# A change to a kernel

A Trainium2 kernel in raw Bass. Each change is traced through the code before it is run; then its result is given, and at the end why.

## The inputs

The reference program's inputs, by name, type and shape:

~~~text
L0_attn_hidden_states: float32 [8, 512, 128]
L0_attn_attention_mask: float32 [4, 128]
L0_attn_rel_embeddings: float32 [64, 128]
L0_attn_Wq: float32 [128, 128]
L0_attn_bq: float32 [128]
L0_attn_Wk: float32 [128, 128]
L0_attn_bk: float32 [128]
L0_attn_Wv: float32 [128, 128]
L0_attn_bv: float32 [128]
L0_attn_Wo: float32 [128, 128]
L0_attn_bo: float32 [128]
L0_attn_ln_scale: float32 [128]
L0_attn_ln_bias: float32 [128]
L0_ffn_weight: float32 [128, 128]
L1_attn_Wz_f: float32 [128, 128]
L1_attn_bz_f: float32 [128]
L1_attn_Wh_f: float32 [128, 128]
L1_attn_bh_f: float32 [128]
L1_attn_Wz_b: float32 [128, 128]
L1_attn_bz_b: float32 [128]
L1_attn_Wh_b: float32 [128, 128]
L1_attn_bh_b: float32 [128]
L1_attn_W_out: float32 [256, 128]
L1_attn_b_out: float32 [128]
L1_ffn_w_router: float32 [128, 8]
L1_ffn_wi: float32 [8, 128, 512]
L1_ffn_wo: float32 [8, 512, 128]
L2_attn_context: float32 [2, 256, 96]
L2_attn_Wq: float32 [128, 1024]
L2_attn_Wk: float32 [96, 1024]
L2_attn_Wv: float32 [96, 1024]
L2_attn_Wout: float32 [1024, 128]
L2_attn_bout: float32 [128]
L2_ffn_W_r: float32 [128, 128]
L2_ffn_W_k: float32 [128, 128]
L2_ffn_W_v: float32 [128, 128]
L2_ffn_mu_r: float32 [128]
L2_ffn_mu_k: float32 [128]
L3_attn_qkv_w: float32 [384, 128]
L3_attn_qkv_b: float32 [384]
L3_attn_kn_g: float32 [8]
L3_attn_kn_b: float32 [8]
L3_attn_vn_g: float32 [8]
L3_attn_vn_b: float32 [8]
L3_attn_temperature: float32 [16, 1, 1]
L3_attn_attn_bias: float32 [16, 8, 8]
L3_attn_p1_w: float32 [128, 128]
L3_attn_p1_b: float32 [128]
L3_attn_p2_w: float32 [128, 128]
L3_attn_p2_b: float32 [128]
L3_ffn_norm_g: float32 [128]
L3_ffn_norm_b: float32 [128]
L3_ffn_slot_g: float32 [128]
L3_ffn_slot_b: float32 [128]
L3_ffn_scale: float32 [1]
L3_ffn_slot_embeds: float32 [16, 64, 128]
L3_ffn_Wg: float32 [16, 128, 256]
L3_ffn_bg: float32 [16, 256]
L3_ffn_Wu: float32 [16, 128, 256]
L3_ffn_bu: float32 [16, 256]
L3_ffn_Wd: float32 [16, 256, 128]
L3_ffn_bd: float32 [16, 128]
~~~

## The kernel

This version passes the check below. Parts that the changes do not touch are left out, as marked.

~~~python
import numpy as np
from contextlib import ExitStack
import concourse.bass as bass
from concourse import mybir
F32 = mybir.dt.float32
F32R = mybir.dt.float32r
BF = mybir.dt.bfloat16
ACT = mybir.ActivationFunctionType
ALU = mybir.AluOpType
AX = mybir.AxisListType
NB, NT, NH = 8, 32, 16
SEQ = 512
NBH = NB * NH
SLOTS = 6
ROW = 4 * 256 + 4 * 192
BACK_D = 960
BACK = BACK_D + 4 * 192
# ... lines 18 to 31 left out
def constants():
    c = {}
    c["ident"] = np.eye(128, dtype=np.float32)
# ... lines 35 to 63 left out
class Engine:
    def __init__(self, handle, own):
        self.e, self.own, self.n, self.seen = handle, own, 0, {}
    def wait_ge(self, sem, value):
        if value > self.seen.get(sem.name, 0):
            self.seen[sem.name] = value
            self.e.wait_ge(sem, value)
# ... lines 71 to 75 left out
class Arena:
    def __init__(self, nc, ar, at):
        self.nc, self.ar, self.at, self.top, self.n = nc, ar, at, 0, 0
# ... lines 79 to 84 left out
    def take(self, *dims, rows=128):
        n = int(np.prod(dims))
        ap = self.ar[0:rows, self.top:self.top + n]
        self.top += -(-n // 8) * 8
        assert self.top <= self.ar.shape[1], self.top
        return self.view(ap, dims)
# ... lines 91 to 144 left out
def program(nc, a, out):
    ctx = ExitStack()
    with ctx:
        def sem(name):
            return ctx.enter_context(nc.semaphore(name))
# ... lines 150 to 156 left out
        ident = sb("ident", [128, 128])
        NMV = sb("NMV", [128, NT, 2])
        ar_at = -(-nc.sbuf_base // 32) * 32
        AR = sb("AR", [128, 40700])
        XNr = nc.alloc_sbuf_tensor_at("XNr", [128, NT, 128], F32R, offset=xn_at)
        XTr = nc.alloc_sbuf_tensor_at("XTr", [128, NT * 128], F32R, offset=xt_at)
        PS = ctx.enter_context(nc.psum_tensor("PS", [128, 8, 512], F32))
        scr = nc.dram_tensor("scr", [SLOTS, 128 * ROW], F32, kind="Internal").ap()
        qsc = nc.dram_tensor("qsc", [2 * QSZ], BF, kind="Internal").ap()
        pgd = nc.dram_tensor("pgd", [128, 3, 256], BF, kind="Internal").ap()
        own = {k: sem("own_" + k) for k in ("pe", "dv", "ac", "po", "sp")}
        ld_id, ld_x, ld_pos = sem("ld_id"), sem("ld_x"), sem("ld_pos")
        ld = [sem(f"ld{k}") for k in range(4)]
        n_v, n_q, n_y, n_xd, n_xp, n_tr, n_xt = (sem("n_" + k) for k in ("v", "q", "y", "xd", "xp", "tr", "xt"))
# ... lines 171 to 175 left out
            if not known:
                stats(dv, mv[:, sl, :], t["st"][:, sl, :], X[:, sl, :])
            dv.settle()
            ts(dv, t["v"][:, sl], mv[:, sl, 1], 1e-5, None, ALU.add).then_inc(n_v, 1)
        def norm_scale(dv, L, t, c, pool, known):
            sl = slice(8 * c, 8 * c + 8)
            mv = NMV if known else t["mv"]
            dv.wait_ge(n_v, 4 * L + c + 1)
            dv.wait_ge(n_q, 4 * L + c + 1)
            newton(dv, t["y"][:, sl], t["v"][:, sl], t["tmp"][:, sl]).then_inc(n_y, 1)
            dv.wait_ge(n_y, 4 * L + c + 1)
            for i in range(8 * c, 8 * c + 8):
                if i % 8 not in pool:
                    ins = ts(dv, XN[:, i, :], X[:, i, :], mv[:, i, 0:1], t["y"][:, i:i + 1], ALU.subtract, ALU.mult)
            ins.then_inc(n_xd, 1)
        def norm_dv(dv, L, t, pool, known):
            for c in range(5):
                if c < 4:
                    norm_stats(dv, L, t, c, known)
                if c:
                    norm_scale(dv, L, t, c - 1, pool, known)
        def norm_po(po, L, t, pool, known):
            mv = NMV if known else t["mv"]
            for c in range(4):
                po.wait_ge(n_y, 4 * L + c + 1)
                for i in range(8 * c, 8 * c + 8):
                    if i % 8 in pool:
                        ts(po, XN[:, i, :], X[:, i, :], mv[:, i, 0:1], t["y"][:, i:i + 1], ALU.subtract, ALU.mult).then_inc(n_xp, 1)
        def norm_root(ac, L, t, c):
            sl = slice(8 * c, 8 * c + 8)
            ac.wait_ge(n_v, 4 * L + c + 1)
            act(ac, t["tmp"][:, sl], t["v"][:, sl], ACT.Sqrt).then_inc(n_q, 1)
        def norm_ac(ac, L, t):
            for c in range(4):
                norm_root(ac, L, t, c)
        def norm_xt1(ac, L, k, bank):
            ac.wait_ge(n_tr, 8 * L + k + 1)
            copy(ac, XT[:, k * 512:k * 512 + 512], PS[:, bank, :]).then_inc(n_xt, 1)
        def norm_xt(ac, L):
            for k in range(8):
                norm_xt1(ac, L, k, k)
        def norm_tr(pe, L, k, pooled, bank):
            pe.wait_ge(n_xd, 4 * L + k // 2 + 1)
            pe.wait_ge(n_xp, pooled)
            for j in range(4):
                ins = pe.e.transpose(PS[:, bank, j * 128:j * 128 + 128], XN[:, 4 * k + j, :], ident[:, :])
            ins.then_inc(n_tr, 1)
        def norm_pe(pe, L, n_pool):
            for k in range(8):
                norm_tr(pe, L, k, n_pool(k // 2), k)
        def tr(pe, out, in_):
            k = in_.shape[0]
            return pe.e.transpose(out, in_, ident[0:k, 0:k])
        A0 = Arena(nc, AR, ar_at)
        ptb = A0.take(5, 4, 512)
        wq, wk, wv, wo, sw = (A0.take(128) for _ in range(5))
        skm = A0.take(2, 2, 64)
        lnsc, lnb, bvt, bot = (A0.take(128) for _ in range(4))
        colb, pat, mask16, far, gdif = A0.take(2), A0.take(3), A0.take(16), A0.take(2), A0.take(1)
        relT, oh, bkt = ptb[:, 0, 0, 0:64], ptb[0:64, 0, 1, 0:258], ptb[0:64, 0, 2, 0:128]
        posk, PGF, PGR = ptb[0:64, 1, 0, 0:128], ptb[:, 1, 1, 0:256], ptb[:, 1, 2, 0:256]
        PGS = ptb[:, 1, 3, 0:384].bitcast(BF).rearrange("p (a s) -> p a s", a=3)
        zero = flat(ptb[:, 2, :, :])
        PGO = A0.take16(2, 16, 128)
        OPN = 3
        OP = [[A0.take16(4, 512) for _ in range(3)] for _ in range(OPN)]
        SEL, SELD = A0.take(2, 16, 4), A0.take(2, 16)
        XF = A0.take(3, 512)
        PARTS = [A0.take16(3, 512) for _ in range(3)]
        VA = [A0.take(4, 16, 9) for _ in range(2)]
        GG = [A0.take(ROW) for _ in range(3)]
        GC = [g[:, 0:1024].rearrange("p (f c) -> p f c", c=256) for g in GG]
        GD = [g[:, 1024:1792].rearrange("p (f c) -> p f c", c=192) for g in GG]
        XNf = XN[:, :, :].rearrange("p a b -> p (a b)")
        CD = [A0.take(BACK), XNf[:, 0:BACK], XNf[:, BACK:2 * BACK]]
        OS = XNf[:, 2 * BACK:2 * BACK + 512]
        G0A = [A0.take(2, 4, 16), XNf[:, 2 * BACK + 512:2 * BACK + 640].rearrange("p (x q h) -> p x q h", x=2, q=4)]
        PBN = 3
        PB = [A0.take(512) for _ in range(PBN)]
        TMP = [A0.take(4, 3, 64) for _ in range(2)]
# ... lines 256 to 261 stand in the diff
        nst4 = A0.take(4, 6)
        lst, lmv, ly, lv, ltmp = A0.take(4, 6), A0.take(4, 2), A0.take(4), A0.take(4), A0.take(4)
        NT0 = dict(st=flat(PB[0].rearrange("p (a b) -> p a b", b=1))[:, 0:192].rearrange("p (a b) -> p a b", b=6),
                   mv=PB[1][:, 0:64].rearrange("p (a b) -> p a b", b=2),
                   y=PB[2][:, 0:32], v=PB[2][:, 64:96], tmp=PB[2][:, 128:160])
# ... lines 267 to 274 stand in the diff
        m_mm, m_ac, m_dv, sp_a, sp_p = (sem("l0_" + k) for k in ("m_mm", "m_ac", "m_dv", "sp_a", "sp_p"))
        tn_v, tn_q, tn_n, t1_ok = (sem("l0_" + k) for k in ("tn_v", "tn_q", "tn_n", "t1"))
        qw = [sem(f"l0_qw{k}") for k in range(2)]
        opl = [sem(f"l0_opl{k}") for k in range(OPN)]
        wr = [sem(f"l0_wr{k}") for k in range(3)]
        rd = [sem(f"l0_rd{k}") for k in range(3)]
        STEPS0 = 4 * NBH + 20
        LAST = [30] * NB + [20]
        def small(u):
            b, r = divmod(u, 64)
            uses = []
            if b + 1 < NB and b < NB:
                uses += [(k, b + 1, 0) for k, at in (("q", 1), ("k", 3), ("far", 5), ("g0", 7), ("v", 20)) if r == at]
            if b < NB and r in (26, 42, 58):
                uses.append(("heads", b, (r - 26) // 16))
            if b >= 1:
                uses += [(k, b - 1, 3 if k == "heads" else 0)
                         for k, at in (("heads", 10), ("ct", 12), ("mo", 14), ("sw", 15)) if r == at]
            return uses
        order = [(k, 0, 0) for k in ("q", "k", "far", "g0", "v")]
        for u in range(STEPS0):
            order += small(u)
        number, emptied, n_ac, n_dv = {}, [], 0, 0
        for i, use in enumerate(order):
            number[use] = i
            if use[0] in ("q", "k", "far", "g0", "ct"):
                n_ac += 1
                emptied.append((m_ac, n_ac))
            else:
                n_dv += 1
                emptied.append((m_dv, n_dv))
        def loaded(en, G):
            en.wait_ge(opl[G % OPN], 96 * (G // OPN + 1))
        def l0_pe(pe):
            pe.wait_ge(ld_id, 16)
            pe.wait_ge(ld_pos, 64)
            mm(pe, PS[0:64, 7, 0:128], relT, wk, True, True).then_inc(set_mm, 1)
            pe.wait_ge(set_dv, 1)
            mm(pe, PS[:, 6, 0:256], posk, oh[:, 0:256], True, True)
            mm(pe, PS[:, 6, 256:258], posk, oh[:, 256:258], True, True).then_inc(set_mm, 1)
            def bank(use):
                i = number[use]
                if i:
                    pe.wait_ge(*emptied[i - 1])
                return PS[:, B_M, :]
            def small_mm(use):
                what, b, g = use
                ps = bank(use)
                if what in ("q", "k"):
                    ins = mm(pe, ps, wq if what == "q" else wk, XT[:, b * SEQ:b * SEQ + SEQ], True, True)
                elif what == "far":
                    pe.wait_ge(*emptied[number["q", b, 0]])
                    pe.wait_ge(*emptied[number["k", b, 0]])
                    pe.wait_ge(sel_ok, 1)
                    mm(pe, ps[0:64, :], SEL[:, 0].rearrange("p a b -> p (a b)"), XF[:, 0, :], True, False)
                    ins = mm(pe, ps[0:64, :], SEL[:, 1].rearrange("p a b -> p (a b)"), XF[:, 1, :], False, True)
                elif what == "g0":
                    pe.wait_ge(*emptied[number["k", b, 0]])
                    for x in range(2):
                        for q in range(4):
                            ins = mm(pe, ps[:, 64 * x + 16 * q:64 * x + 16 * q + 16], XF[:, x, q * 128:q * 128 + 128], SELD[:, x],
                                     True, True)
                elif what == "v":
                    for q in range(4):
                        i = b * 4 + q
                        ins = mm(pe, ps[:, q * 128:q * 128 + 128], XT[:, i * 128:i * 128 + 128], wv, True, True)
                elif what == "heads":
                    pe.wait_ge(os_c, 4 * b + g + 1)
                    for q in range(4):
                        ins = tr(pe, ps[:, q * 128:q * 128 + 128], OS[:, q * 128:q * 128 + 128])
                elif what == "ct":
                    pe.wait_ge(*emptied[number["heads", b, 3]])
                    for q in range(4):
                        ins = tr(pe, ps[:, q * 128:q * 128 + 128], CT[:, q, :, :, :].rearrange("p g h d -> p (g h d)"))
                elif what == "mo":
                    pe.wait_ge(*emptied[number["ct", b, 0]])
                    for q in range(4):
                        i = b * 4 + q
                        mm(pe, ps[:, q * 128:q * 128 + 128], CTT[:, q * 128:q * 128 + 128], wo, True, False)
                        ins = mm(pe, ps[:, q * 128:q * 128 + 128], XT[:, i * 128:i * 128 + 128], ident[:, :], False, True)
                else:
                    pe.wait_ge(sgn, 1)
                    for q in range(4):
                        i = b * 4 + q
                        ins = mm(pe, ps[:, q * 128:q * 128 + 128], XT[:, i * 128:i * 128 + 128], sw, True, True)
                ins.then_inc(m_mm, 1)
            def g_of(n, x):
                G, hh = divmod(n, 4)
                loaded(pe, G)
                pe.wait_ge(g_o, 2 * n + x)
                for q in range(4):
# ... lines 366 to 392 stand in the diff
                T = PS[:, 3 + v % 2, :]
                pe.wait_ge(s_ex, v + 1)
                if v >= 2:
                    pe.wait_ge(to_a, v - 1)
                for jb in range(4):
                    ins = tr(pe, T[:, jb * 128:jb * 128 + 128], PB[v % PBN][:, jb * 128:jb * 128 + 128])
                ins.then_inc(t_mm, 1)
            def pv(G, jb):
                b, g = divmod(G, 4)
                OB = PS[:, B_PV, :]
                if jb == 0:
                    pe.wait_ge(to_a, 16 * G + 16)
                    pe.wait_ge(*emptied[number["v", b, 0]])
                    if G:
                        pe.wait_ge(os_c, G)
                for hh in range(4):
                    ins = mm(pe, OB[32 * hh:32 * hh + 9, :], VA[b % 2][:, jb, g * 4 + hh, :], ptb[:, (4 * G + hh) % 5, jb, :],
                             jb == 0, jb == 3)
                if jb == 3:
                    ins.then_inc(pv_mm, 1)
            norm_tr(pe, 0, 0, 1, 0)
            norm_tr(pe, 0, 1, 1, 1)
            pe.wait_ge(ld[0], 12 * 16)
            pe.wait_ge(set_dv, 4)
            pe.wait_ge(n_xt, 1)
            for what in ("q", "k", "far", "g0", "v"):
                small_mm((what, 0, 0))
            for k in range(2, 8):
                if k >= 4:
                    pe.wait_ge(n_xt, k - 3)
                norm_tr(pe, 0, k, k // 2 + 1, k % 4)
            pe.wait_ge(pg_r, 12 * 16)
            pe.wait_ge(dv_init, GG_0)
            for n in range(4):
                g_of(n, 0)
                g_of(n, 1)
            pe.wait_ge(n_xt, 8)
            for u in range(STEPS0):
                n, ib = divmod(u, 4)
                for use in small(u):
                    small_mm(use)
# ... lines 434 to 445 stand in the diff
            dv.wait_ge(set_mm, 1)
            tt(dv, posk, PS[0:64, 7, 0:128], bkt, ALU.add).then_inc(set_dv, 1)
            for k in range(3):
                dv.e.memset(GG[k], 0.0).then_inc(dv_init, 1)
            dv.wait_ge(set_mm, 2)
            dv.e.tensor_copy(PGF[:, 0:128], PS[:, 6, 0:128]).then_inc(set_dv, 1)
            ts(dv, PGF[:, 128:256], PS[:, 6, 128:256], SC, None, ALU.mult).then_inc(set_dv, 1)
            dv.e.tensor_copy(far, PS[:, 6, 256:258]).then_inc(set_dv, 1)
            dv.wait_ge(set_ac, 1)
            dv.wait_ge(set_dv, 4)
            tt(dv, PGR, PGF, PGS[:, 0], ALU.subtract).then_inc(set_dv, 1)
            dv.e.memset(PS[:, B_PV, :], 0.0).then_inc(dv_init, 1)
            dv.wait_ge(ld_x, 16)
            norm_stats(dv, 0, NT0, 0, False)
            dv.wait_ge(set_dv, 5)
            dv.wait_ge(set_ac, 2)
            tt(dv, PGS[:, 2], PGR, PGS[:, 1], ALU.subtract).then_inc(set_dv, 1)
            dv.wait_ge(ld[0], 12 * 16)
            ts(dv, colb[:, 0:1], colb[:, 0:1], SC, None, ALU.mult).then_inc(set_dv, 1)
            norm_scale(dv, 0, NT0, 0, (7,), False)
            norm_stats(dv, 0, NT0, 1, False)
            dv.step(dv.e.memset(SEL, 0.0))
            dv.settle()
            for x in range(2):
                for y in range(2):
                    dv.step(ts(dv, SEL[:, x, :, 2 * x + y], mask16, far[:, y:y + 1], None, ALU.mult))
            dv.step(tt(dv, gdif, far[:, 0:1], far[:, 1:2], ALU.subtract))
            dv.settle()
            dv.step(ts(dv, SEL[:, 1], SEL[:, 1], SC, None, ALU.mult))
            dv.step(ts(dv, SELD[:, 0], mask16, gdif, None, ALU.mult))
            dv.settle()
            ts(dv, SELD[:, 1], SELD[:, 0], SC, None, ALU.mult).then_inc(sel_ok, 1)
            def pattern(k):
                dv.wait_ge(dv_init, PT_0)
                for x in range(3):
                    ts(dv, flat(OP[k][x]), zero, pat[:, x:x + 1], None, ALU.add).then_inc(op_init, 1)
            norm_scale(dv, 0, NT0, 1, (7,), False)
            norm_stats(dv, 0, NT0, 2, False)
            pattern(0)
            norm_scale(dv, 0, NT0, 2, (7,), False)
            norm_stats(dv, 0, NT0, 3, False)
            pattern(1)
            norm_scale(dv, 0, NT0, 3, (7,), False)
            pattern(2)
            def v_out(b):
                dv.wait_ge(m_mm, number["v", b, 0] + 1)
                dv.wait_ge(po_init, VA_0)
                if b >= 2:
                    dv.wait_ge(pv_mm, 4 * (b - 1))
                tt(dv, VA[b % 2][:, :, :, 0:8], PS[:, B_M, :].rearrange("p (q h d) -> p q h d", q=4, h=16),
                   bc(bvt.rearrange("p (h d) -> p h d", h=16).unsqueeze(1), [128, 4, 16, 8]), ALU.add).then_inc(m_dv, 1)
            def g_out(n, x):
                dv.wait_ge(g_mm, 2 * n + x + 1)
                dv.wait_ge(p_cr, 3 * n + 1)
                dv.wait_ge(dv_init, GG_0)
                if n >= 3:
                    dv.wait_ge(wr[n % 3], 16 * (n // 3))
                dst = GC[n % 3][:, :, 64:192] if x == 0 else GD[n % 3][:, :, 0:128]
                step = TMP[n % 2][:, :, x:x + 2, :].rearrange("p f a c -> p f (a c)")
                tt(dv, dst, quarters(PS[:, B_G, :]), step, ALU.add).then_inc(g_o, 1)
            def add(v):
                n, ib = divmod(v, 4)
                S = PS[:, v % 3, :]
                lo, hi = max(0, 128 * ib - 64), min(512, 128 * ib + 192)
                o = 64 - 128 * ib
                dv.wait_ge(s_mm, v + 1)
                dv.wait_ge(rd[n % 3], 16 * (n // 3 + 1))
                tt(dv, S[:, lo:hi], S[:, lo:hi], CD[n % 3][:, 256 * ib + lo + o:256 * ib + hi + o], ALU.add).then_inc(s_ad, 1)
                dv.wait_ge(s_ad, v + 1)
                if v >= 8:
                    dv.wait_ge(s_ex, v - 7)
                minus_max(dv, MX[:, v % 8:v % 8 + 1], S).then_inc(s_mx, 1)
            def heads_out(b, g):
                ps = PS[:, B_M, :].rearrange("p (q h r) -> p q h r", q=4, h=4)
                dv.wait_ge(m_mm, number["heads", b, g] + 1)
                dv.settle()
                dv.step(dv.e.reciprocal(RD, ps[:, :, :, 8]))
                dv.settle()
                if b and g == 0:
                    dv.wait_ge(m_mm, number["ct", b - 1, 0] + 1)
# ... lines 526 to 554 left out
            for u in range(STEPS0 + 1):
                n, ib = divmod(u, 4)
                b, r = divmod(u, 64)
                if 0 <= u - 1 < 4 * NBH:
                    add(u - 1)
                if ib in (1, 3) and n + 4 < NBH:
                    g_out(n + 4, ib // 2)
# ... lines 562 to 570 left out
        def l0_ac(ac):
# ... lines 572 to 586 left out
                elif what == "far":
                    copy(ac, XF[0:64, 2, :], ps[0:64, :]).then_inc(m_ac, 1)
                else:
                    act(ac, XF[:, k, :], ps, ACT.Identity, bias=colb[:, k:k + 1], scale=1.0 if k else SC).then_inc(m_ac, 1)
            def split_ac(b, k, half):
                n = 64 if k == 2 else 128
                P, x, tmp = PARTS[k][0:n], XF[0:n, k, :], XR[0:n]
                if half == 0:
                    ac.wait_ge(*emptied[number[("q", "k", "far")[k], b, 0]])
                    if b:
                        ac.wait_ge(qw[(b - 1) % 2], 208 * ((b - 1) // 2 + 1))
                    copy(ac, P[:, 0], x).then_inc(sp_a, 1)
                else:
                    ac.wait_ge(sp_p, 6 * b + 2 * k + 1)
                    copy(ac, P[:, 1], tmp).then_inc(sp_a, 1)
            def exp(v):
                ac.wait_ge(s_mx, v + 1)
                if v >= PBN:
                    ac.wait_ge(t_mm, v - PBN + 1)
                act(ac, PB[v % PBN], PS[:, v % 3, :], ACT.Exp, bias=MX[:, v % 8:v % 8 + 1]).then_inc(s_ex, 1)
            def p_out(v):
                n, ib = divmod(v, 4)
                ac.wait_ge(t_mm, v + 1)
                if n >= 5:
                    ac.wait_ge(pv_mm, (n - 5) // 4 + 1)
                copy(ac, ptb[:, n % 5, :, ib * 128:ib * 128 + 128], quarters(PS[:, 3 + v % 2, :])).then_inc(to_a, 1)
            def os_out(G):
                ac.wait_ge(pv_mm, G + 1)
                if G:
                    ac.wait_ge(m_mm, number["heads", (G - 1) // 4, (G - 1) % 4] + 1)
                copy(ac, OS, PS[:, B_PV, :]).then_inc(os_c, 1)
            def ct_out(b):
                ac.wait_ge(m_mm, number["ct", b, 0] + 1)
                ac.wait_ge(t1_ok, b)
                copy(ac, CTT, PS[:, B_M, :]).then_inc(m_ac, 1)
            xf_out("q", 0)
            xf_out("k", 0)
            split_ac(0, 0, 0)
            norm_root(ac, 0, NT0, 1)
            xf_out("far", 0)
            split_ac(0, 0, 1)
            xf_out("g0", 0)
            split_ac(0, 1, 0)
            norm_root(ac, 0, NT0, 2)
            norm_xt1(ac, 0, 1, 1)
            norm_xt1(ac, 0, 2, 2)
            norm_xt1(ac, 0, 3, 3)
            split_ac(0, 1, 1)
            norm_root(ac, 0, NT0, 3)
            split_ac(0, 2, 0)
            norm_xt1(ac, 0, 4, 0)
            norm_xt1(ac, 0, 5, 1)
            split_ac(0, 2, 1)
            norm_xt1(ac, 0, 6, 2)
            norm_xt1(ac, 0, 7, 3)
            act(ac, sw, sw, ACT.Sign).then_inc(sgn, 1)
            for u in range(STEPS0 + 1):
                n, ib = divmod(u, 4)
                b, r = divmod(u, 64)
                if 0 <= u - 2 < 4 * NBH:
                    exp(u - 2)
                if 0 <= u - 5 < 4 * NBH:
                    p_out(u - 5)
                if b + 1 < NB and b < NB:
                    if r in (2, 4, 6, 8):
                        xf_out(("q", "k", "far", "g0")[r // 2 - 1], b + 1)
                    if r in (7, 10, 13, 16, 19, 22):
                        split_ac(b + 1, (r - 7) // 6, (r - 7) // 3 % 2)
                G, k = divmod(u - 25, 16)
                if k == 0 and 0 <= G < 4 * NB:
                    os_out(G)
                if b >= 1:
                    if r == 13:
                        ct_out(b - 1)
                    if r == 17:
                        ac.wait_ge(tn_v, b)
                        act(ac, ltmp, lv, ACT.Sqrt).then_inc(tn_q, 1)
        def l0_po(po):
            po.e.memset(PGO, 0.0).then_inc(po_init, 1)
            for k in range(2):
# ... lines 667 to 672 stand in the diff
                po.wait_ge(sp_a, 6 * b + 2 * k + 1 + half)
                po.wait_ge(sp_p, 6 * b + 2 * k + half)
                if half == 0:
                    tt(po, tmp, x, P[:, 0], ALU.subtract).then_inc(sp_p, 1)
                else:
                    tt(po, P[:, 2], tmp, P[:, 1], ALU.subtract).then_inc(sp_p, 1)
            def corr(n):
                b, h = divmod(n, 16)
                step = G0A[b % 2][:, :, :, h:h + 1]
                po.wait_ge(*emptied[number["g0", b, 0]])
                if n >= 2:
                    po.wait_ge(g_o, 2 * (n - 1))
                band = TMP[n % 2][:, :, 0::2, :].rearrange("p f x c -> p x f c")
                tt(po, band, bc(skm[:, 0].unsqueeze(2), [128, 2, 4, 64]), bc(step, [128, 2, 4, 64]), ALU.mult).then_inc(p_cr, 1)
            def beside(n):
                step = G0A[n // 16 % 2][:, :, :, n % 16:n % 16 + 1]
                if n >= 3:
                    po.wait_ge(wr[n % 3], 16 * (n // 3))
                for x, dst in ((0, GC[n % 3][:, :, 0:64]), (1, GD[n % 3][:, :, 128:192])):
                    tt(po, dst, bc(skm[:, 1, x].unsqueeze(1), [128, 4, 64]), bc(step[:, x], [128, 4, 64]), ALU.mult).then_inc(p_cr, 1)
            def tail(b):
                xs = slice(b * 4, b * 4 + 4)
                po.wait_ge(tn_n, b + 1)
                po.step(tt(po, T1, T1, bc(lnsc.unsqueeze(1), [128, 4, 128]), ALU.mult))
                po.settle()
                po.step(tt(po, T1, T1, bc(lnb.unsqueeze(1), [128, 4, 128]), ALU.add))
                po.settle()
                po.wait_ge(*emptied[number["sw", b, 0]])
                tt(po, X[:, xs, :], X[:, xs, :], T1, ALU.add).then_inc(t1_ok, 1)
            def norm7(c):
                po.wait_ge(n_y, c + 1)
                i = 8 * c + 7
                ts(po, XN[:, i, :], X[:, i, :], NT0["mv"][:, i, 0:1], NT0["y"][:, i:i + 1], ALU.subtract, ALU.mult).then_inc(n_xp, 1)
            norm7(0)
            for k in range(3):
                split(0, k, 0)
                norm7(k + 1)
                split(0, k, 1)
            po.wait_ge(ld[0], 12 * 16)
            po.wait_ge(po_init, TMP_0)
            po.wait_ge(dv_init, GG_0)
            for n in range(5):
                corr(n)
                beside(n)
            for u in range(STEPS0 + 1):
                n, ib = divmod(u, 4)
                b, r = divmod(u, 64)
                if ib == 1 and n + 5 < NBH:
                    corr(n + 5)
                if ib == 3 and n + 5 < NBH:
                    beside(n + 5)
                if b + 1 < NB and b < NB and r in (8, 11, 14, 17, 20, 23):
                    split(b + 1, (r - 8) // 6, (r - 8) // 3 % 2)
                if b >= 1 and r == LAST[b] - 4 + 3 * (b == NB):
                    tail(b - 1)
        def l0_sp(sp):
            sp.wait_ge(set_dv, 6)
            sp.wait_ge(set_ac, 2)
            sp.e.dma_start(pgd, PGS).then_inc(pg_w, 16)
            sp.wait_ge(pg_w, 16)
            sp.wait_ge(po_init, PGO_0)
            for k, parts in enumerate(((0, 1, 2, 0, 1, 0), (0, 0, 0, 1, 1, 2))):
                for x, part in enumerate(parts):
                    src = bass.AP(pgd.tensor, part * 256 + k * 128, [[768, 8], [8 * 768, 16], [1, 128]])
                    sp.e.dma_start(PGO[8 * x:8 * x + 8, k], src).then_inc(pg_r, 16)
            def q_write(b, k):
                base = b % 2 * QSZ + k * 16 * 48 * 512
                sp.wait_ge(sp_p, 6 * b + 2 * k + 2)
                sp.wait_ge(sp_a, 6 * b + 2 * k + 2)
                if b >= 2:
                    loaded(sp, 4 * (b - 2) + 2)
                    loaded(sp, 4 * (b - 2) + 3)
                if k == 2:
                    sp.e.dma_start(bass.AP(qsc.tensor, base, [[1536, 64], [1, 1536]]),
                                   flat(PARTS[2][0:64])).then_inc(qw[b % 2], 16)
                    return
                for x, part in enumerate((0, 0, 0, 1, 1, 2) if k == 0 else (0, 1, 2, 0, 1, 0)):
                    sp.e.dma_start(bass.AP(qsc.tensor, base + x * 8 * 512, [[48 * 512, 16], [512, 8], [1, 512]]),
                                   PARTS[k][:, part, :]).then_inc(qw[b % 2], 16)
            def load_group(G):
                b, g = divmod(G, 4)
                o, base, done = OP[G % OPN], b % 2 * QSZ, opl[G % OPN]
                rows = lambda k: bass.AP(qsc.tensor, base + (k * 16 + 4 * g) * 48 * 512, [[512, 48], [48 * 512, 4], [1, 512]])
# ... lines 756 to 760 left out
                sp.e.dma_start(o[0][0:48], rows(0)).then_inc(done, 16)
                sp.e.dma_start(o[0][48:54], bass.AP(qsc.tensor, far_, [[512, 6], [6144, 4], [1, 512]])).then_inc(done, 16)
                for x in (1, 2):
                    sp.e.dma_start(o[x][0:48], rows(1)).then_inc(done, 16)
                    sp.e.dma_start(o[x][54:57], bass.AP(qsc.tensor, far_ + (1 + x) * 1536, [[512, 3], [6144, 4], [1, 512]])
                                   ).then_inc(done, 16)
            def write(n):
                sp.wait_ge(g_o, 2 * n + 2)
                sp.wait_ge(p_cr, 3 * n + 3)
                if n >= SLOTS:
                    sp.wait_ge(rd[(n - SLOTS) % 3], 16 * ((n - SLOTS) // 3 + 1))
                sp.e.dma_start(bass.AP(scr.tensor, n % SLOTS * 128 * ROW, [[ROW, 128], [1, ROW]]), GG[n % 3]).then_inc(wr[n % 3], 16)
            def read(n):
# ... lines 774 to 779 left out
                sp.e.dma_start(CD[n % 3], src).then_inc(rd[n % 3], 16)
# ... lines 781 to 790 left out
            for u in range(4 * NBH):
                n, ib = divmod(u, 4)
# ... lines 793 to 795 left out
                if u % 16 == 2 and u // 16 + 2 < NBH // 4:
                    load_group(u // 16 + 2)
                if ib == 1 and n + 2 < NBH:
                    read(n + 2)
                if ib == 3 and n + 4 < NBH:
                    write(n + 4)
        def after_l0(en):
            en.wait_ge(s_mm, 4 * NBH)
# ... lines 804 to 809 left out
            en.wait_ge(p_cr, 3 * NBH)
# ... lines 811 to 826 left out
        HT = [A1.take(4, 512) for _ in range(2)]
# ... lines 828 to 832 left out
        on_po, cx_dv, u_mm, a_ac, g_dv, gz_po, sc_dv, bo_po, so_mm, so_dv = (
            sem("l1_" + k) for k in ("ones", "c1x", "u_mm", "sig", "g_dv", "gz_po", "scan", "bout", "so_mm", "so_dv"))
        rt_mm, rt_dv, rt_ac = (sem("l1_rt_" + k) for k in ("mm", "dv", "ac"))
        xh_ac, xl_po, d_dv, di_mm, xin_ac = (sem("l1_" + k) for k in ("xh", "xl", "d", "di_mm", "xin"))
        up_mm, ge_ac, dn_mm, eo_dv = (sem("l1_" + k) for k in ("up_mm", "gelu", "dn_mm", "eo"))
        cd_dv, cd_po, ct_mm, cc_ac, cm_mm, cx1_dv = (sem("l1_" + k) for k in ("cd_dv", "cd_po", "ct_mm", "cc", "cm_mm", "cx"))
# ... lines 839 to 843 left out
        def l1_pe(pe):
# ... lines 845 to 901 left out
            def down(e):
                pv_ = PS[:, 4 + e % 2 * 2:6 + e % 2 * 2, :].rearrange("p k (g c) -> p (k g) c", c=128)
                rows, H = slice(64 * (e % 2), 64 * (e % 2) + 64), HT[e % 2]
# ... lines 905 to 907 left out
                for g, f in [(g + x, f) for g in range(4) for f in range(4) for x in (0, 4)]:
                    ins = mm(pe, pv_[rows, g, :], H[:, f, g * 64:g * 64 + 64], wo2[:, e, f, :], f == 0, f == 3)
# ... lines 910 to 945 left out
        def l1_dv(dv):
# ... lines 947 to 1002 left out
            def scan(u):
                rv = slice(None, None, -1) if u % 2 else slice(None)
                H = H_[u % 4]
# ... lines 1006 to 1031 left out
            for e in range(8):
                rows = slice(64 * (e % 2), 64 * (e % 2) + 64)
                pv_ = PS[:, 4 + e % 2 * 2:6 + e % 2 * 2, :].rearrange("p k (g c) -> p (k g) c", c=128)
                dv.wait_ge(dn_mm, e + 1)
                dv.e.tensor_copy(EO1[rows, e // 2, :, :], pv_[rows, :, :]).then_inc(eo_dv, 1)
# ... lines 1037 to 1049 left out
        def l1_ac(ac):
# ... lines 1051 to 1056 left out
            for u in range(16):
                d = u % 2
                p0, p1 = PS[:, 2 * u % 4, :], PS[:, (2 * u + 1) % 4, :]
# ... lines 1060 to 1063 left out
                act(ac, A_[u % 3], p0, ACT.Sigmoid, bias=c1x[:, 2 * d:2 * d + 1], scale=-1.0).then_inc(a_ac, 1)
                act(ac, Z_[u % 3], p0, ACT.Sigmoid, bias=c1[:, 2 * d:2 * d + 1]).then_inc(a_ac, 1)
                ac.wait_ge(u_mm, 2 * u + 2)
                act(ac, G_[u % 3], p1, ACT.Sigmoid, bias=c1[:, 2 * d + 1:2 * d + 2]).then_inc(a_ac, 1)
# ... lines 1068 to 1126 left out
        ctxT = A2.take(512, rows=96)
        wkT, wvT, wqT, wout2 = A2.take(8, 96), A2.take(8, 96), A2.take(8, 128), A2.take(8, 128)
        GU = [A2.take(1024, rows=96) for _ in range(2)]
# ... lines 1130 to 1139 left out
        gu_mm, gu_ac, mv_mm, mv_ac, mv_dv, mu_dv, xh2_ac, xl2_dv = (
            sem("l2_" + k) for k in ("gu_mm", "gu_ac", "mv_mm", "mv_hi", "mv_lo", "mu", "xh", "xl"))
        s2_mm, s2_mx, s2_ex, s2_rc, nd_dv, nd_po, t2_mm, hi2_ac, lo2_dv, pv2_mm, oc2_ac = (
            sem("l2_" + k) for k in ("s_mm", "s_mx", "s_ex", "s_rc", "nd_dv", "nd_po", "t_mm", "hi", "lo", "pv", "oc"))
        mi_mm, mi_dv, fz_po, fx_ac, fx_dv, fk_po, fr_ac, fo_po = (
            sem("l2_" + k) for k in ("mi_mm", "mi_dv", "fz", "fx_ac", "fx_dv", "fk", "fr", "fo"))
# ... lines 1146 to 1154 left out
        def l2_pe(pe):
# ... lines 1156 to 1185 left out
            def p_tr(v):
                T = PS[:, 3 + v % 2, :]
                pe.wait_ge(*normed(v))
                if v >= 2:
                    pe.wait_ge(lo2_dv, v - 1)
                for jb in range(4):
                    ins = tr(pe, T[:, jb * 128:jb * 128 + 128], PB2[v % 4][:, jb * 128:jb * 128 + 128])
                ins.then_inc(t2_mm, 1)
# ... lines 1194 to 1223 left out
            for u in range(STEPS2):
                if 0 <= u - 5 < NV2:
                    p_tr(u - 5)
# ... lines 1227 to 1234 left out
        def l2_dv(dv):
# ... lines 1236 to 1280 left out
            def lo(v):
# ... lines 1282 to 1297 left out
            for u in range(STEPS2 + 2):
# ... lines 1299 to 1301 left out
                if 0 <= u - 7 < NV2:
                    lo(u - 7)
# ... lines 1304 to 1322 left out
        def l2_ac(ac):
# ... lines 1324 to 1347 left out
            def hi(v):
# ... lines 1349 to 1359 left out
            for u in range(STEPS2):
# ... lines 1361 to 1363 left out
                if 0 <= u - 6 < NV2:
                    hi(u - 6)
# ... lines 1366 to 1457 left out
        f_pe, f_dv, f_ac, f_po = (sem("l3_front_" + k) for k in ("pe", "dv", "ac", "po"))
        s3_mm, s3_mx, s3_ex, s3_rc, nd3_dv, nd3_po, t3_mm, hi3_ac, lo3_dv, pv3_mm, so3_ac = (
            sem("l3_" + k) for k in ("s_mm", "s_mx", "s_ex", "s_rc", "nd_dv", "nd_po", "t_mm", "hi", "lo", "pv", "slots"))
        wg_ld, wd_ld = [sem(f"l3_wg{k}") for k in range(3)], [sem(f"l3_wd{k}") for k in range(3)]
        pr_ac, pr_po, up3_mm, ge3_ac, gg_dv, dn3_mm, eo3_dv, eh_ac, el_po = (
            sem("l3_" + k) for k in ("pr_ac", "pr_po", "up", "gelu", "gg", "dn", "eo", "eh", "el"))
        c_mj, c_ot, c_dn, c_tr, c_x = (sem("l3_c_" + k) for k in ("mj", "ot", "dn", "tr", "x"))
        o_st = sem("out_st")
        F_PE = {0: "q", 1: "kv0", 2: "kv1", 14: "km", 17: "kq", 19: "p1", 21: "p2", 28: "tr"}
        F_DV = {2: "kv0", 3: "kv1", 4: "s1", 8: "v1", 10: "vn", 15: "km", 18: "ta", 22: "x2", 23: "nv", 25: "xn", 30: "lo"}
        F_AC = {1: "qt", 7: "sq", 9: "root", 20: "gelu", 24: "root2", 29: "hi", 30: "xnh"}
        F_PO = {0: "x1", 5: "vs", 11: "gb", 26: "ngb", 31: "lo"}
# ... lines 1470 to 1479 left out
        def f_empty(en, use):
            what, b = use
            if what in ("q", "p1"):
                en.wait_ge(f_ac, cnt_ac["qt" if what == "q" else "gelu", b])
            else:
                en.wait_ge(f_dv, cnt_dv[{"kv0": "kv0", "kv1": "kv1", "km": "km", "kq": "ta", "p2": "x2", "tr": "lo",
# ... lines 1486 to 1491 left out
        def l3_pe(pe):
# ... lines 1493 to 1495 left out
            def front(what, b):
# ... lines 1497 to 1515 left out
                elif what == "p1":
# ... lines 1517 to 1531 left out
            def scores(v):
                b, p = divmod(v, 8)
                sl, sp_ = slice(b * SEQ, b * SEQ + SEQ), slice(p * 128, p * 128 + 128)
                pe.wait_ge(f_dv, max(cnt_dv["lo", b], cnt_dv["slo1", 0]))
                pe.wait_ge(f_ac, max(cnt_ac["hi", b], cnt_ac["shi1", 0]))
# ... lines 1537 to 1539 left out
            def p_tr(v):
                T = PS[:, 2 + v % 2, :]
                if v % 4 == 1:
                    pe.wait_ge(nd3_po, v // 4 + 1)
                else:
                    pe.wait_ge(nd3_dv, v - (v + 2) // 4 + 1)
                if v >= 2:
                    pe.wait_ge(lo3_dv, v - 1)
                for jb in range(4):
                    ins = tr(pe, T[:, jb * 128:jb * 128 + 128], PB3[v % 4][:, jb * 128:jb * 128 + 128])
                ins.then_inc(t3_mm, 1)
            def pv(g, j):
# ... lines 1552 to 1554 left out
                if j == 0:
# ... lines 1556 to 1558 left out
                    pe.wait_ge(f_po, cnt_po["lo", b])
# ... lines 1560 to 1564 left out
            for u in range(STEPS3):
                v = u - LEAD
                if 0 <= v - 5 < NV3:
                    p_tr(v - 5)
# ... lines 1569 to 1575 left out
        def l3_dv(dv):
# ... lines 1577 to 1583 left out
            def front(what, b):
# ... lines 1585 to 1641 left out
                elif what == "lo":
                    sl = slice(b * SEQ, b * SEQ + SEQ)
                    dv.wait_ge(f_ac, cnt_ac["hi", b])
# ... lines 1645 to 1675 left out
            def lo(v):
# ... lines 1677 to 1691 left out
            for u in range(STEPS3):
                v = u - LEAD
                if 0 <= v - 7 < NV3:
                    lo(v - 7)
# ... lines 1696 to 1703 left out
        def l3_ac(ac):
# ... lines 1705 to 1709 left out
            def front(what, b):
# ... lines 1711 to 1724 left out
                elif what == "gelu":
                    ac.wait_ge(f_pe, cnt_pe["p1", b])
                    if b + 1 < NB:
                        ac.wait_ge(f_dv, cnt_dv["v1", b + 1])
                    ins = act(ac, HG, PS[:, f_bank["p1", b], :], ACT.Gelu, bias=cols3[:, 1:2])
# ... lines 1730 to 1732 left out
                elif what == "hi":
# ... lines 1734 to 1746 left out
            def hi(v):
# ... lines 1748 to 1758 left out
            for u in range(STEPS3):
                v = u - LEAD
                if 0 <= v - 6 < NV3:
                    hi(v - 6)
# ... lines 1763 to 1826 left out
        def ex_pe(pe):
            def up(e):
                H = HV[e % 2]
# ... lines 1830 to 1839 left out
            def down(e):
                rows = slice(64 * (e % 2), 64 * (e % 2) + 64)
# ... lines 1842 to 1846 left out
                for g, f in [(g + x, f) for g in range(4) for f in range(2) for x in (0, 4)]:
                    ins = mm(pe, pv_[rows, g, :], GB[e % 2][:, f, g * 64:g * 64 + 64], WD[e % 3][:, f, :], f == 0, f == 1)
# ... lines 1849 to 1854 left out
        def ex_dv(dv):
            dv.wait_ge(ld[3], NL3 + 16)
            def eo(e):
                rows = slice(64 * (e % 2), 64 * (e % 2) + 64)
                pv_ = PS[:, 4 + e % 2 * 2:6 + e % 2 * 2, :].rearrange("p k (g c) -> p (k g) c", c=128)
                dv.wait_ge(dn3_mm, e + 1)
                tt(dv, EO[rows, e // 2, :, :], pv_[rows, :, :], bc(bd[rows, e // 2, :].unsqueeze(1), [64, 8, 128]),
# ... lines 1862 to 1871 left out
        def ex_ac(ac):
            def prep(e):
                H = HV[e % 2]
# ... lines 1875 to 1895 left out
        def ex_po(po):
            def prep(e):
                H = HV[e % 2]
# ... lines 1899 to 1919 left out
        def co_pe(pe):
# ... lines 1921 to 1926 left out
            def p_tr(v):
                T = PS[:, 4 + v % 2, :]
                pe.wait_ge(s3_ex, NV3 + v + 1)
                if v >= 2:
                    pe.wait_ge(lo3_dv, NV3 + v - 1)
                for jb in range(4):
                    ins = tr(pe, T[:, jb * 128:jb * 128 + 128], PBC[v % 3][:, jb * 128:jb * 128 + 128])
                ins.then_inc(t3_mm, 1)
# ... lines 1935 to 1947 left out
            for u in range(NVC + 13):
                if 0 <= u - 4 < NVC:
                    p_tr(u - 4)
# ... lines 1951 to 1961 left out
        def co_dv(dv):
# ... lines 1963 to 1974 left out
            def lo(v):
# ... lines 1976 to 1995 left out
            for u in range(NVC + 13):
                if 0 <= u - 6 < NVC:
                    lo(u - 6)
# ... lines 1999 to 2006 left out
        def co_ac(ac):
# ... lines 2008 to 2013 left out
            def hi(v):
# ... lines 2015 to 2020 left out
            for u in range(NVC + 13):
                if 0 <= u - 5 < NVC:
                    hi(u - 5)
# ... lines 2024 to 2085 left out
        def run_sp(g):
            sp = Engine(g, own["sp"])
            sp.e.dma_start(ident[:, :], a["ident"]).then_inc(ld_id, 16)
# ... lines 2089 to 2173 left out
~~~

## The check

Each version is built for the chip and then run in the instruction-level simulator with its race detector on. The run must end, and the outputs must be finite and agree with the reference within bounds. A version can fail by a data race, a semaphore race, a deadlock, NaN or inf, wrong values, a read of memory that it has not written, or a refusal by the build. The simulator fills memory that was never written with NaN and refuses most reads of bytes that still belong to an earlier tile.

## Change 1, to the kernel above

~~~diff
--- before.py
+++ after.py
@@ -256,6 +256,7 @@
         CT = A0.take(4, 4, 4, 8)
         RD = A0.take(4, 4)
         MX = A0.take(8)
+        Z64 = A0.take(64, rows=64)
         T1 = A0.take(4, 128)
         XR = A0.take(512)
         CTT = flat(T1)
@@ -267,8 +268,9 @@
         B_PV, B_G, B_M = 5, 6, 7
         dv_init, po_init, op_init = sem("dv_init"), sem("po_init"), sem("op_init")
         PT_0, GG_0 = 1, 5
-        PGO_0, VA_0, TMP_0 = 1, 3, 5
+        PGO_0, VA_0, TMP_0, Z_0 = 1, 3, 5, 6
         sgn, set_mm, set_dv, set_ac, sel_ok, pg_w, pg_r = (sem("set_" + k) for k in ("sgn", "mm", "dv", "ac", "sel", "pgw", "pgr"))
+        c_mm = sem("l0_c_mm")
         s_mm, s_ad, s_mx, s_ex, t_mm, to_a = (sem("l0_" + k) for k in ("s_mm", "s_ad", "s_mx", "s_ex", "t_mm", "to_a"))
         g_mm, g_o, p_cr = (sem("l0_" + k) for k in ("g_mm", "g_o", "p_cr"))
         pv_mm, os_c = sem("l0_pv"), sem("l0_os")
@@ -366,27 +368,42 @@
                     ins = mm(pe, PS[:, B_G, q * 128:q * 128 + 128], OP[G % OPN][x][:, hh, q * 128:q * 128 + 128],
                              PGO[:, x, n % 16, :], True, True)
                 ins.then_inc(g_mm, 1)
+            def frame(v, k, lo, hi, p0=0, p1=128):
+                return CD[v // 4 % 3][p0:p1, BACK_D + 192 * k + lo:BACK_D + 192 * k + hi]
+            def below(v):
+                n, ib = divmod(v, 4)
+                S = PS[:, v % 3, :]
+                if v >= 3:
+                    pe.wait_ge(s_ex, v - 2)
+                pe.wait_ge(rd[n % 3], 16 * (n // 3 + 1))
+                if ib < 3:
+                    jb = ib + 1
+                    ins = band(S[:, 128 * jb:128 * jb + 64], frame(v, jb, -64, 64, 0, 64), ident[0:64, 0:64], True)
+                    if ib:
+                        ins.then_inc(c_mm, 1)
             def scores(v):
                 n, ib = divmod(v, 4)
                 G, hh = divmod(n, 4)
                 OQ, OL, OU = OP[G % OPN]
                 S = PS[:, v % 3, :]
-                DB = lambda jb, lo, hi: CD[n % 3][:, BACK_D + 192 * jb + lo:BACK_D + 192 * jb + hi]
                 loaded(pe, G)
-                if v >= 3:
-                    pe.wait_ge(s_ex, v - 2)
-                pe.wait_ge(rd[n % 3], 16 * (n // 3 + 1))
                 q = OQ[:, hh, ib * 128:ib * 128 + 128]
-                pe.e.matmul(S[:, 128 * ib:128 * ib + 128], DB(ib, 64, 192), ident[:, :], start=True, stop=True, is_transpose=True)
+                if ib == 0:
+                    pe.wait_ge(po_init, Z_0)
+                    band(S[0:64, 0:64], Z64, ident[0:64, 0:64], True)
+                if ib == 3:
+                    band(S[:, 384:512], frame(v, 3, 64, 192), ident[:, :], True)
                 if ib:
                     jb = ib - 1
-                    add(S[0:64, 128 * jb + 64:128 * jb + 128], DB(jb, 192, 256), ident[:, 64:128], False)
+                    pe.wait_ge(c_mm, 2 * n + min(ib, 2))
+                    band(S[0:64, 128 * jb + 64:128 * jb + 128], frame(v, jb, 192, 256, 64, 128), ident[64:128, 64:128], ib < 3)
                 if ib < 3:
-                    jb = ib + 1
-                    add(S[64:128, 128 * jb:128 * jb + 64], DB(jb, 0, 64), ident[:, 0:64], False)
+                    band(S[:, 128 * ib:128 * ib + 128], frame(v, ib, 64, 192), ident[:, :], False)
                 if ib:
                     add(S[:, 0:128 * ib], q, OL[:, hh, 0:128 * ib], True)
                 add(S[:, 128 * ib:512], q, OU[:, hh, 128 * ib:512], True).then_inc(s_mm, 1)
+            def band(out, lhsT, rhs, start):
+                return pe.e.matmul(out, lhsT, rhs, start=start, stop=start, is_transpose=True, skip_group_check=True)
             def add(out, lhsT, rhs, stop):
                 return pe.e.matmul(out, lhsT, rhs, start=False, stop=stop, skip_group_check=True)
             def p_tr(v):
@@ -434,12 +451,14 @@
                 if ib in (0, 2) and n + 4 < NBH:
                     g_of(n + 4, ib // 2)
                 if n < NBH:
+                    below(u)
+                if 0 <= u - 4 < 4 * NBH:
+                    p_tr(u - 4)
+                if n < NBH:
                     scores(u)
                 G, r = divmod(u - 21, 16)
                 if 0 <= G < 4 * NB and r < 4:
                     pv(G, r)
-                if 0 <= u - 4 < 4 * NBH:
-                    p_tr(u - 4)
         def l0_dv(dv):
             dv.e.memset(zero, 0.0).then_inc(dv_init, 1)
             dv.wait_ge(ld_pos, 64)
@@ -667,6 +686,7 @@
                 po.e.memset(VA[k], 1.0).then_inc(po_init, 1)
             for k in range(2):
                 po.e.memset(TMP[k], 0.0).then_inc(po_init, 1)
+            po.e.memset(Z64, 0.0).then_inc(po_init, 1)
             def split(b, k, half):
                 n = 64 if k == 2 else 128
                 P, x, tmp = PARTS[k][0:n], XF[0:n, k, :], XR[0:n]
~~~

### Trace

1. Hunks in order.
 - Arena: `Z64 = A0.take(64, rows=64)` adds 64 fp32 columns and shifts `T1`, `XR` and the small tiles.
 - Semaphores: `Z_0 = 6` on `po_init`, and a new `c_mm`.
 - `scores`: split into `below(v)` and the rest. `band` issues fp32 transposes with K = 64 or 128 and mixed `start`. Score banks 0 to 2, `CD`, `ident` and `Z64` are touched, and the `s_ex` and `rd` waits move into `below`.
 - PE loop: `below(u)`, then `p_tr(u-4)`, then `scores(u)`, then `pv`. `p_tr` used to come last.
 - `l0_po`: one memset of `Z64` with an increment.

2. Space, in columns of `AR`, taking `take16` as half width (its body is left out).
 - ptb 10240, five weights 640, skm 256, four vectors 512, small 48: 11696.
 - PGO 2048, OP 9216: 22960. SEL and SELD 160, XF 1536, PARTS 2304, VA 1152: 28112.
 - GG 5376, CD 1728, G0A 128, PB 1536, TMP 1536: 38416.
 - CT 512, RD 16, MX 8, Z64 64, T1 512, XR 512: 40040. Tail 80: 40120.
 The assert bound is 40700, so 580 columns remain (2320 bytes).

3. Who writes `Z64`? The increments on `po_init` are PGO 1, VA 2 and 3, TMP 4 and 5, Z64 6. PE issues `pe.wait_ge(po_init, Z_0)` with 6 before the first use. The count needs all six memsets, whichever ends first, so the read is ordered. After the layer, `after_l0` waits for `s_mm` at 4*NBH, and PE completes matmuls in program order, so later reuse of the bytes follows the last read.

4. Shapes of the pieces. The old call `DB(jb, 0, 64)` with `ident[:, 0:64]` gave rows 64:128 the frame columns 0..63 of partitions 0:64. The new `frame(v, jb, -64, 64, 0, 64)` is lhsT [64,128] with rhs [64,64], out [128,64]. Rows 64:128 get frame columns 0..63, as before. The lower piece takes partitions 64:128 and `ident[64:128, 64:128]`, which is an identity and starts on the same partition as lhsT. Its out is [64,64] at rows 0:64, equal to the old one. The lowest index, at jb = 1, is BACK_D + 128, inside `CD`. The highest, at jb = 3, is 960 + 576 + 192 = 1728, equal to BACK.

5. Does `below` leave garbage in rows 0:64? Those rows receive frame columns -64..-1, which are columns 128..191 of frame jb-1, real diagonal values that do not belong there. The Trainium skill, on PSUM, states that `first_mm` clears the bits over the whole 2 KiB bank in the 32-partition quadrants written, and that a matmul without it overwrites where the bit is clear.
 - ib = 0: `band(S[0:64, 0:64], Z64, ..., True)` clears the bits of quadrants 0 and 1 across the bank. Columns 128:192 of rows 0:64 have clear bits, and the `OU` add over 0:512 overwrites the garbage. Quadrants 2 and 3 keep their bits, so rows 64:128 accumulate.
 - ib = 1 and 2: the lower piece has `ib < 3` true as `start`, with M = 64, and clears the same two quadrants. The `OU` add again replaces the garbage.
 - ib = 3: there is no `below`. The diagonal has start True over all quadrants, then the lower piece goes in with start False on clear bits.

6. Does the diagonal survive with start False? At ib = 1, columns 128:256: `below` set bits only at 256:320, the lower piece set 64:128 in quadrants 0 and 1. The diagonal columns are clear, so it overwrites and, as an fp32 transpose, sets its bits. At ib = 0, columns 0:64 of rows 0:64 hold zeros with the bit set; adding to zero or overwriting gives the same value. Then `OL` and `OU` add onto the bits set and overwrite elsewhere. Every column of the 512 is covered, so initial NaN does not survive.

7. Row tiles. `below` runs on array rows 0:64 and the lower piece on rows 64:128, both into one bank and quadrants 0 and 1. The skill's PSUM page says two different row tiles may collide there. Increments come at ib = 1 and 2 only. Head 0: `below(1)` makes 1, `scores(1)` waits 0 + min(1,2) = 1; `below(2)` makes 2, `scores(2)` waits 2. Head 127: 255 and 256, waits 255 and 256. At ib = 3 the wait is 2n + 2, already met, and no 64-row tile at row 0 wrote that bank in this step. At ib = 0 both `below` and `Z64` use rows 0:64. The increment hangs on the producing matmul, so it is a completion signal. Between a K = 128 matmul and the 64-row lower piece no wait stands; those share array rows 64:128 and are not two row tiles of one tiling mode, and matmuls complete in order.

8. Bank reuse. `below(v)` writes bank v%3 after `s_ex` >= v-2, that is after exp(v-3) has read it, and exp follows both DVE passes. The DVE `add(v)` waits for `s_mm`, which only `scores(v)` raises, so no other engine is in the bank between the two halves. The `rd` wait stands outside `if ib < 3`, so ib = 3 still has it. The reuse wait of `read(n)` is in left-out lines; `below` precedes the same `s_mm`, so any such wait covers it.

9. Can the move of `p_tr` deadlock? At u = 27, `below` needs exp(24), at ACT step 26, after p_out(20) at ACT step 25, which needs `pv_mm` 1, raised at PE step 24. `p_tr(23)` needs exp(23) and `to_a` 22, p_out(21), at ACT step 26. All come from earlier PE steps. exp(24) needs `t_mm` 22, p_tr(21), PE step 25. At u = 21, `pv(0,0)` needs p_out(15), hence p_tr(15) at step 19. At the first trips, `p_tr(0)` at u = 4 needs exp(0), whose scores came at step 0. At the tail, u = 512 to 515, only `p_tr` and `pv` remain, and `p_tr(511)` waits exp(511), scores done at 511. No wait reaches forward.

10. Legality. All band operands are fp32 in SBUF with output in fp32 PSUM, start partitions are 0 or 64, and each output lies in one bank. Whether the builder limits `is_transpose` with `start=False` is not printed; `band` passes `skip_group_check=True`. PE now also reads only half the partitions of each off-diagonal frame, and the added columns -64..-1 are columns 128..191 of frame jb-1, real diagonal values inside `CD`, so no unwritten byte is added. `Z64` memset on the Pool engine is SBUF only.

11. Weighing. No fault was found. The riskiest access is the garbage `below` puts into rows 0:64; it is closed by the `True` on `Z64` and by `ib < 3` as the start flag. Next is the row-tile pair, closed by `pe.wait_ge(c_mm, 2 * n + min(ib, 2))`. The residue is builder treatment of the start-less transpose and the simulator's view of mixed tiles. The forecast is a pass.

Verdict before the run: it passes the check (chance of passing: 77 in 100).

### Result

The version passed the check. It also gave the right result on a Trainium2 chip.

## Why change 1 passed

A near version failed with a data race:

~~~text
PsumBankConflict: PSUM bank conflict (core 0): PE WRITE(PS) and the earlier PE WRITE(PS) both use PSUM bank 1, partitions 0-31, and nothing orders them: the earlier instruction is PE instruction #93 and engine PE is only synchronized with PE instructions through #83. PSUM collision: two Tensor Engine matmuls from different row tiles (stationary operands at SBUF partitions 0 and 64, tiling mode 64x128) write the same PSUM bank quadrant (partitions 0-127 and 0-63) without ordering. The PE array runs different row tiles of one tiling mode concurrently; on trn2 this is NRT error 1004 (PSUM_COLLISION) at 4 or more fp32 columns per matmul and silently wrong sums at 1-2 columns.
[cut]
~~~

From that version to this one:

~~~diff
--- before.py
+++ after.py
@@ -271,4 +271,5 @@
         PGO_0, VA_0, TMP_0, Z_0 = 1, 3, 5, 6
         sgn, set_mm, set_dv, set_ac, sel_ok, pg_w, pg_r = (sem("set_" + k) for k in ("sgn", "mm", "dv", "ac", "sel", "pgw", "pgr"))
+        c_mm = sem("l0_c_mm")
         s_mm, s_ad, s_mx, s_ex, t_mm, to_a = (sem("l0_" + k) for k in ("s_mm", "s_ad", "s_mx", "s_ex", "t_mm", "to_a"))
         g_mm, g_o, p_cr = (sem("l0_" + k) for k in ("g_mm", "g_o", "p_cr"))
@@ -368,4 +369,17 @@
                              PGO[:, x, n % 16, :], True, True)
                 ins.then_inc(g_mm, 1)
+            def frame(v, k, lo, hi, p0=0, p1=128):
+                return CD[v // 4 % 3][p0:p1, BACK_D + 192 * k + lo:BACK_D + 192 * k + hi]
+            def below(v):
+                n, ib = divmod(v, 4)
+                S = PS[:, v % 3, :]
+                if v >= 3:
+                    pe.wait_ge(s_ex, v - 2)
+                pe.wait_ge(rd[n % 3], 16 * (n // 3 + 1))
+                if ib < 3:
+                    jb = ib + 1
+                    ins = band(S[:, 128 * jb:128 * jb + 64], frame(v, jb, -64, 64, 0, 64), ident[0:64, 0:64], True)
+                    if ib:
+                        ins.then_inc(c_mm, 1)
             def scores(v):
                 n, ib = divmod(v, 4)
@@ -373,28 +387,22 @@
                 OQ, OL, OU = OP[G % OPN]
                 S = PS[:, v % 3, :]
-                DB = lambda jb, lo, hi, p0=0, p1=128: CD[n % 3][p0:p1, BACK_D + 192 * jb + lo:BACK_D + 192 * jb + hi]
                 loaded(pe, G)
-                if v >= 3:
-                    pe.wait_ge(s_ex, v - 2)
-                pe.wait_ge(rd[n % 3], 16 * (n // 3 + 1))
                 q = OQ[:, hh, ib * 128:ib * 128 + 128]
-                if ib < 3:
-                    jb = ib + 1
-                    band(S[:, 128 * jb:128 * jb + 64], DB(jb, -64, 64, 0, 64), ident[0:64, 0:64], True)
-                    if ib == 0:
-                        pe.wait_ge(po_init, Z_0)
-                        band(S[0:64, 0:64], Z64, ident[0:64, 0:64], True)
-                else:
-                    band(S[:, 384:512], DB(3, 64, 192), ident[:, :], True)
+                if ib == 0:
+                    pe.wait_ge(po_init, Z_0)
+                    band(S[0:64, 0:64], Z64, ident[0:64, 0:64], True)
+                if ib == 3:
+                    band(S[:, 384:512], frame(v, 3, 64, 192), ident[:, :], True)
                 if ib:
                     jb = ib - 1
-                    band(S[0:64, 128 * jb + 64:128 * jb + 128], DB(jb, 192, 256, 64, 128), ident[64:128, 64:128], ib < 3)
+                    pe.wait_ge(c_mm, 2 * n + min(ib, 2))
+                    band(S[0:64, 128 * jb + 64:128 * jb + 128], frame(v, jb, 192, 256, 64, 128), ident[64:128, 64:128], ib < 3)
                 if ib < 3:
-                    band(S[:, 128 * ib:128 * ib + 128], DB(ib, 64, 192), ident[:, :], False)
+                    band(S[:, 128 * ib:128 * ib + 128], frame(v, ib, 64, 192), ident[:, :], False)
                 if ib:
                     add(S[:, 0:128 * ib], q, OL[:, hh, 0:128 * ib], True)
                 add(S[:, 128 * ib:512], q, OU[:, hh, 128 * ib:512], True).then_inc(s_mm, 1)
             def band(out, lhsT, rhs, start):
-                pe.e.matmul(out, lhsT, rhs, start=start, stop=start, is_transpose=True, skip_group_check=True)
+                return pe.e.matmul(out, lhsT, rhs, start=start, stop=start, is_transpose=True, skip_group_check=True)
             def add(out, lhsT, rhs, stop):
                 return pe.e.matmul(out, lhsT, rhs, start=False, stop=stop, skip_group_check=True)
@@ -444,10 +452,12 @@
                     g_of(n + 4, ib // 2)
                 if n < NBH:
+                    below(u)
+                if 0 <= u - 4 < 4 * NBH:
+                    p_tr(u - 4)
+                if n < NBH:
                     scores(u)
                 G, r = divmod(u - 21, 16)
                 if 0 <= G < 4 * NB and r < 4:
                     pv(G, r)
-                if 0 <= u - 4 < 4 * NBH:
-                    p_tr(u - 4)
         def l0_dv(dv):
             dv.e.memset(zero, 0.0).then_inc(dv_init, 1)
~~~

The change easily breaks at ib = 1 and 2, where two half-height transposes write one score bank. `below` takes its stationary operand from partitions 0:64 and writes `S[:, 128 * jb:128 * jb + 64]` on all 128 rows. The lower piece takes partitions 64:128 and writes rows 0:64.

The rule stands in the PSUM skill page and in the message: different row tiles of one tiling mode must not write one bank and quadrant unordered, and PE queue order is not enough.

The near version issued the same two `band` calls in succession with no wait. Its message names stationary operands at partitions 0 and 64, outputs on partitions 0-127 and 0-63, and bank 1; the likely pair is that of v = 1.

Here `ins.then_inc(c_mm, 1)` sits on the transpose itself, and `pe.wait_ge(c_mm, 2 * n + min(ib, 2))` stands before the lower piece. Head 0 gives 1 and 2, head 127 gives 255 and 256. At ib = 0 both half pieces use partitions 0:64; at ib = 3 `below` issues no transpose. Moving `p_tr` between the halves gives PE other work.

Values hold because the 64-row start pieces clear the bits of rows 0:64, so the later adds overwrite the stray columns of `below`.

The trace in hindsight. Step 7 decided it: it found the row-tile pair and closed it with the right wait, recounted as 1, 2, 255 and 256.

Step 4 is false in "The lowest index, at jb = 1, is BACK_D + 128": that holds for `below`, but `frame(v, ib, 64, 192)` at ib = 0 starts at BACK_D + 64, still inside `CD`.

Step 9 is false in "u = 512 to 515, only `p_tr` and `pv` remain": no `pv` falls there. `pv` for G = 31 runs at u = 517 to 520, and small products follow at 522, 524, 526 and 527.

The space sum rested on the unseen `take16`, and step 8 on the unseen wait of `read`. The pass settles the doubt that the builder might refuse `is_transpose` with `start=False`; the chip's right result was reported separately.

To carry over. When a full-height PE transpose is split into pieces whose stationary operands start at partitions 0 and 64, check that each pair with different start partitions and one tiling mode sharing a PSUM bank and quadrant has a semaphore wait or an explicit drain between them, and which has_written bits each start piece clears.
